# Reordering the VectorE step of the first (text cross-attention) layer: softmax first, block-diagonal keys one unit ahead

A Trainium2 kernel in raw Bass, reviewed for correctness before it was run.

## The reference

~~~python
import numpy as np
import jax
import jax.numpy as jnp
def _softmax(x, axis=-1):
    return jax.nn.softmax(x, axis=axis)
def _gelu(x):
    return jax.nn.gelu(x, approximate=True)
def _silu(x):
    return jax.nn.silu(x)
def _sigmoid(x):
    return jax.nn.sigmoid(x)
def _layernorm(x, axis=-1, eps=1e-05):
    m = jnp.mean(x, axis=axis, keepdims=True)
    v = jnp.var(x, axis=axis, keepdims=True)
    return (x - m) / jnp.sqrt(v + eps)
def _scatter_add(tgt, idx, src, axis=0):
    return tgt.at[idx].add(src)
def _segment_sum(src, seg, n):
    return jax.ops.segment_sum(src, seg, n)
kernel_name = 'mk_xattn_seq_d2_seqx_r8_c1c2a3'
def setup_inputs(seed: int=0):
    np.random.seed(seed)
    _w = jnp.asarray
    def _rec_inputs():
        import jax
        import jax.numpy as jnp
        _rk = jax.random.key(seed)
        x = -0.0001108 + 0.9999 * jax.random.normal(jax.random.fold_in(_rk, 1), (128, 64, 160), jnp.float32)
        _lenS = 64 - jax.random.randint(jax.random.fold_in(_rk, 7), (128,), 0, max(1, 64 // 4) + 1, jnp.int32)
        _lenS2 = 64 - jax.random.randint(jax.random.fold_in(_rk, 8), (128,), 0, max(1, 64 // 4) + 1, jnp.int32)
        _ctx_2048P = jax.random.normal(jax.random.fold_in(_rk, 11), (128, 16, 256), jnp.float32)
        _ctx_2048c = jax.random.dirichlet(jax.random.fold_in(_rk, 511), 0.3 * jnp.ones((16,), jnp.float32), (128, 64))
        _ctx_2048t = jnp.einsum('bsk,bkd->bsd', _ctx_2048c, _ctx_2048P)
        _ctx_2048t = _ctx_2048t * jax.lax.rsqrt(jnp.mean(jnp.square(_ctx_2048t)) + 1e-12) * 0.953939
        ctx_2048 = -0.000395056 + 1.00006 * (_ctx_2048t + 0.3 * jax.random.normal(jax.random.fold_in(_rk, 611), (128, 64, 256), jnp.float32))
        return (x, ctx_2048)
    x, ctx_2048 = _rec_inputs()
    def _L0_xattn_setup():
        import jax, jax.numpy as jnp
        import numpy as np
        NUM_HEADS = 20
        TEXT_LEN = 77
        IP_SCALE = 1.0
        def _attend(q, k, v, sm_scale):
            scores = jnp.einsum('bhsd,bhld->bhsl', q, k) * sm_scale
            probs = jax.nn.softmax(scores, axis=-1)
            return jnp.einsum('bhsl,bhld->bhsd', probs, v)
        def _split_heads(x, h):
            b, s, c = x.shape
            return x.reshape(b, s, h, c // h).transpose(0, 2, 1, 3)
        def _merge_heads(x):
            b, h, s, d = x.shape
            return x.transpose(0, 2, 1, 3).reshape(b, s, h * d)
        key = jax.random.key(seed)
        ks = jax.random.split(key, 8)
        B, S, C, CC, L = (8, 512, 160, 256, TEXT_LEN + 4)
        sd_q = 1.0 / np.sqrt(C)
        sd_kv = 1.0 / np.sqrt(CC)
        return {'hidden_states': jax.random.normal(ks[0], (B, S, C), jnp.float32), 'encoder_hidden_states': jax.random.normal(ks[1], (B, L, CC), jnp.float32), 'Wq': jax.random.normal(ks[2], (C, C), jnp.float32) * sd_q, 'Wk': jax.random.normal(ks[3], (C, CC), jnp.float32) * sd_kv, 'Wv': jax.random.normal(ks[4], (C, CC), jnp.float32) * sd_kv, 'Wk_ip': jax.random.normal(ks[5], (C, CC), jnp.float32) * sd_kv, 'Wv_ip': jax.random.normal(ks[6], (C, CC), jnp.float32) * sd_kv, 'Wo': jax.random.normal(ks[7], (C, C), jnp.float32) * sd_q, 'bo': jnp.zeros((C,), jnp.float32)}
    _L0_xattn_all = _L0_xattn_setup()
    _L0_xattn_in = {k: v for k, v in _L0_xattn_all.items() if k in ('Wq', 'Wk', 'Wv', 'Wk_ip', 'Wv_ip', 'Wo', 'bo')}
    del _L0_xattn_all
    def _L1_xattn_setup():
        import jax, jax.numpy as jnp
        import numpy as np
        DIM = 160
        HEADS = 20
        DHEAD = 64
        CTX_DIM = 256
        INNER = HEADS * DHEAD
        FF_INNER = 4 * DIM
        SCALE = DHEAD ** (-0.5)
        EPS = 1e-05
        def _layer_norm(x, g, b):
            m = jnp.mean(x, axis=-1, keepdims=True)
            v = jnp.mean(jnp.square(x - m), axis=-1, keepdims=True)
            return (x - m) * jax.lax.rsqrt(v + EPS) * g + b
        def _attention(x, ctx, wq, wk, wv, wo, bo):
            B, N, _ = x.shape
            M = ctx.shape[1]
            q = (x @ wq).reshape(B, N, HEADS, DHEAD).transpose(0, 2, 1, 3)
            k = (ctx @ wk).reshape(B, M, HEADS, DHEAD).transpose(0, 2, 1, 3)
            v = (ctx @ wv).reshape(B, M, HEADS, DHEAD).transpose(0, 2, 1, 3)
            sim = jnp.einsum('bhid,bhjd->bhij', q, k) * SCALE
            attn = jax.nn.softmax(sim, axis=-1)
            out = jnp.einsum('bhij,bhjd->bhid', attn, v)
            out = out.transpose(0, 2, 1, 3).reshape(B, N, INNER)
            return out @ wo + bo
        def _geglu_ff(x, w1, b1, w2, b2):
            h = x @ w1 + b1
            a, gate = jnp.split(h, 2, axis=-1)
            return a * jax.nn.gelu(gate, approximate=False) @ w2 + b2
        key = jax.random.key(seed)
        ks = jax.random.split(key, 16)
        s = 0.02
        d = {'x': jax.random.normal(ks[0], (2, 256, DIM), jnp.float32), 'context': jax.random.normal(ks[1], (2, 77, CTX_DIM), jnp.float32), 'a1_wq': jax.random.normal(ks[2], (DIM, INNER), jnp.float32) * s, 'a1_wk': jax.random.normal(ks[3], (DIM, INNER), jnp.float32) * s, 'a1_wv': jax.random.normal(ks[4], (DIM, INNER), jnp.float32) * s, 'a1_wo': jax.random.normal(ks[5], (INNER, DIM), jnp.float32) * s, 'a1_bo': jnp.zeros((DIM,), jnp.float32), 'a2_wq': jax.random.normal(ks[6], (DIM, INNER), jnp.float32) * s, 'a2_wk': jax.random.normal(ks[7], (CTX_DIM, INNER), jnp.float32) * s, 'a2_wv': jax.random.normal(ks[8], (CTX_DIM, INNER), jnp.float32) * s, 'a2_wo': jax.random.normal(ks[9], (INNER, DIM), jnp.float32) * s, 'a2_bo': jnp.zeros((DIM,), jnp.float32), 'ff_w1': jax.random.normal(ks[10], (DIM, 2 * FF_INNER), jnp.float32) * s, 'ff_b1': jnp.zeros((2 * FF_INNER,), jnp.float32), 'ff_w2': jax.random.normal(ks[11], (FF_INNER, DIM), jnp.float32) * s, 'ff_b2': jnp.zeros((DIM,), jnp.float32), 'ln1_g': jnp.ones((DIM,), jnp.float32), 'ln1_b': jnp.zeros((DIM,), jnp.float32), 'ln2_g': jnp.ones((DIM,), jnp.float32), 'ln2_b': jnp.zeros((DIM,), jnp.float32), 'ln3_g': jnp.ones((DIM,), jnp.float32), 'ln3_b': jnp.zeros((DIM,), jnp.float32)}
        return d
    _L1_xattn_all = _L1_xattn_setup()
    _L1_xattn_in = {k: v for k, v in _L1_xattn_all.items() if k in ('a1_wq', 'a1_wk', 'a1_wv', 'a1_wo', 'a1_bo', 'a2_wq', 'a2_wk', 'a2_wv', 'a2_wo', 'a2_bo', 'ff_w1', 'ff_b1', 'ff_w2', 'ff_b2', 'ln1_g', 'ln1_b', 'ln2_g', 'ln2_b', 'ln3_g', 'ln3_b')}
    del _L1_xattn_all
    return {'x': x, 'ctx_2048': ctx_2048, 'L0_xattn_Wq': _L0_xattn_in['Wq'], 'L0_xattn_Wk': _L0_xattn_in['Wk'], 'L0_xattn_Wv': _L0_xattn_in['Wv'], 'L0_xattn_Wk_ip': _L0_xattn_in['Wk_ip'], 'L0_xattn_Wv_ip': _L0_xattn_in['Wv_ip'], 'L0_xattn_Wo': _L0_xattn_in['Wo'], 'L0_xattn_bo': _L0_xattn_in['bo'], 'L1_xattn_a1_wq': _L1_xattn_in['a1_wq'], 'L1_xattn_a1_wk': _L1_xattn_in['a1_wk'], 'L1_xattn_a1_wv': _L1_xattn_in['a1_wv'], 'L1_xattn_a1_wo': _L1_xattn_in['a1_wo'], 'L1_xattn_a1_bo': _L1_xattn_in['a1_bo'], 'L1_xattn_a2_wq': _L1_xattn_in['a2_wq'], 'L1_xattn_a2_wk': _L1_xattn_in['a2_wk'], 'L1_xattn_a2_wv': _L1_xattn_in['a2_wv'], 'L1_xattn_a2_wo': _L1_xattn_in['a2_wo'], 'L1_xattn_a2_bo': _L1_xattn_in['a2_bo'], 'L1_xattn_ff_w1': _L1_xattn_in['ff_w1'], 'L1_xattn_ff_b1': _L1_xattn_in['ff_b1'], 'L1_xattn_ff_w2': _L1_xattn_in['ff_w2'], 'L1_xattn_ff_b2': _L1_xattn_in['ff_b2'], 'L1_xattn_ln1_g': _L1_xattn_in['ln1_g'], 'L1_xattn_ln1_b': _L1_xattn_in['ln1_b'], 'L1_xattn_ln2_g': _L1_xattn_in['ln2_g'], 'L1_xattn_ln2_b': _L1_xattn_in['ln2_b'], 'L1_xattn_ln3_g': _L1_xattn_in['ln3_g'], 'L1_xattn_ln3_b': _L1_xattn_in['ln3_b']}
def reference(x, ctx_2048, L0_xattn_Wq, L0_xattn_Wk, L0_xattn_Wv, L0_xattn_Wk_ip, L0_xattn_Wv_ip, L0_xattn_Wo, L0_xattn_bo, L1_xattn_a1_wq, L1_xattn_a1_wk, L1_xattn_a1_wv, L1_xattn_a1_wo, L1_xattn_a1_bo, L1_xattn_a2_wq, L1_xattn_a2_wk, L1_xattn_a2_wv, L1_xattn_a2_wo, L1_xattn_a2_bo, L1_xattn_ff_w1, L1_xattn_ff_b1, L1_xattn_ff_w2, L1_xattn_ff_b2, L1_xattn_ln1_g, L1_xattn_ln1_b, L1_xattn_ln2_g, L1_xattn_ln2_b, L1_xattn_ln3_g, L1_xattn_ln3_b):
    import jax
    import jax.numpy as jnp
    def _L0_xattn_ref(hidden_states, encoder_hidden_states, Wq, Wk, Wv, Wk_ip, Wv_ip, Wo, bo):
        import jax, jax.numpy as jnp
        import numpy as np
        NUM_HEADS = 20
        TEXT_LEN = 77
        IP_SCALE = 1.0
        def _attend(q, k, v, sm_scale):
            scores = jnp.einsum('bhsd,bhld->bhsl', q, k) * sm_scale
            probs = jax.nn.softmax(scores, axis=-1)
            return jnp.einsum('bhsl,bhld->bhsd', probs, v)
        def _split_heads(x, h):
            b, s, c = x.shape
            return x.reshape(b, s, h, c // h).transpose(0, 2, 1, 3)
        def _merge_heads(x):
            b, h, s, d = x.shape
            return x.transpose(0, 2, 1, 3).reshape(b, s, h * d)
        residual = hidden_states
        B, S, C = hidden_states.shape
        H = NUM_HEADS
        D = C // H
        sm_scale = 1.0 / jnp.sqrt(jnp.asarray(D, hidden_states.dtype))
        text = encoder_hidden_states[:, :TEXT_LEN, :]
        ip = encoder_hidden_states[:, TEXT_LEN:, :]
        q = _split_heads(hidden_states @ Wq.T, H)
        k = _split_heads(text @ Wk.T, H)
        v = _split_heads(text @ Wv.T, H)
        out_text = _merge_heads(_attend(q, k, v, sm_scale))
        k_ip = _split_heads(ip @ Wk_ip.T, H)
        v_ip = _split_heads(ip @ Wv_ip.T, H)
        out_ip = _merge_heads(_attend(q, k_ip, v_ip, sm_scale))
        out = out_text + IP_SCALE * out_ip
        out = out @ Wo.T + bo
        return out + residual
    def _L1_xattn_ref(x, context, a1_wq, a1_wk, a1_wv, a1_wo, a1_bo, a2_wq, a2_wk, a2_wv, a2_wo, a2_bo, ff_w1, ff_b1, ff_w2, ff_b2, ln1_g, ln1_b, ln2_g, ln2_b, ln3_g, ln3_b):
        import jax, jax.numpy as jnp
        import numpy as np
        DIM = 160
        HEADS = 20
        DHEAD = 64
        CTX_DIM = 256
        INNER = HEADS * DHEAD
        FF_INNER = 4 * DIM
        SCALE = DHEAD ** (-0.5)
        EPS = 1e-05
        def _layer_norm(x, g, b):
            m = jnp.mean(x, axis=-1, keepdims=True)
            v = jnp.mean(jnp.square(x - m), axis=-1, keepdims=True)
            return (x - m) * jax.lax.rsqrt(v + EPS) * g + b
        def _attention(x, ctx, wq, wk, wv, wo, bo):
            B, N, _ = x.shape
            M = ctx.shape[1]
            q = (x @ wq).reshape(B, N, HEADS, DHEAD).transpose(0, 2, 1, 3)
            k = (ctx @ wk).reshape(B, M, HEADS, DHEAD).transpose(0, 2, 1, 3)
            v = (ctx @ wv).reshape(B, M, HEADS, DHEAD).transpose(0, 2, 1, 3)
            sim = jnp.einsum('bhid,bhjd->bhij', q, k) * SCALE
            attn = jax.nn.softmax(sim, axis=-1)
            out = jnp.einsum('bhij,bhjd->bhid', attn, v)
            out = out.transpose(0, 2, 1, 3).reshape(B, N, INNER)
            return out @ wo + bo
        def _geglu_ff(x, w1, b1, w2, b2):
            h = x @ w1 + b1
            a, gate = jnp.split(h, 2, axis=-1)
            return a * jax.nn.gelu(gate, approximate=False) @ w2 + b2
        n = _layer_norm(x, ln1_g, ln1_b)
        x = x + _attention(n, n, a1_wq, a1_wk, a1_wv, a1_wo, a1_bo)
        n = _layer_norm(x, ln2_g, ln2_b)
        x = x + _attention(n, context, a2_wq, a2_wk, a2_wv, a2_wo, a2_bo)
        x = _geglu_ff(_layer_norm(x, ln3_g, ln3_b), ff_w1, ff_b1, ff_w2, ff_b2) + x
        return x
    x = _L0_xattn_ref(x, ctx_2048, L0_xattn_Wq, L0_xattn_Wk, L0_xattn_Wv, L0_xattn_Wk_ip, L0_xattn_Wv_ip, L0_xattn_Wo, L0_xattn_bo)
    x = _L1_xattn_ref(x, ctx_2048, L1_xattn_a1_wq, L1_xattn_a1_wk, L1_xattn_a1_wv, L1_xattn_a1_wo, L1_xattn_a1_bo, L1_xattn_a2_wq, L1_xattn_a2_wk, L1_xattn_a2_wv, L1_xattn_a2_wo, L1_xattn_a2_bo, L1_xattn_ff_w1, L1_xattn_ff_b1, L1_xattn_ff_w2, L1_xattn_ff_b2, L1_xattn_ln1_g, L1_xattn_ln1_b, L1_xattn_ln2_g, L1_xattn_ln2_b, L1_xattn_ln3_g, L1_xattn_ln3_b)
    return x
_drawn_inputs = setup_inputs
def setup_inputs(seed=0):
    import zlib
    import numpy as np
    out = dict(_drawn_inputs(seed))
    spreads = {'L0_xattn_bo': (0.0, 0.1),
     'L1_xattn_a1_bo': (0.0, 0.1),
     'L1_xattn_a2_bo': (0.0, 0.1),
     'L1_xattn_ff_b1': (0.0, 0.8),
     'L1_xattn_ff_b2': (0.0, 0.1),
     'L1_xattn_ln1_g': (1.0, 0.6),
     'L1_xattn_ln1_b': (0.0, 0.477),
     'L1_xattn_ln2_g': (1.0, 0.6),
     'L1_xattn_ln2_b': (0.0, 0.8),
     'L1_xattn_ln3_g': (1.0, 0.6),
     'L1_xattn_ln3_b': (0.0, 0.8)}
    factors = {'L1_xattn_a1_wq': 8.0,
     'L1_xattn_a1_wk': 8.0,
     'L1_xattn_a2_wq': 8.0,
     'L1_xattn_a2_wk': 8.0,
     'L1_xattn_ff_w1': 3.279,
     'L1_xattn_ff_w2': 3.234}
    for name, (base, spread) in spreads.items():
        noise = np.random.default_rng([zlib.crc32(name.encode()), seed]).standard_normal(out[name].shape)
        drawn = base * np.exp(spread * noise) if base else spread * noise
        out[name] = jnp.asarray(drawn.astype(out[name].dtype))
    for name, factor in factors.items():
        out[name] = (out[name] * factor).astype(out[name].dtype)
    return out
~~~

## The kernel before

This version passed the check below.

Parts that the change does not touch are left out, as marked.

~~~python
from contextlib import ExitStack
import numpy as np
from concourse import mybir
import concourse.bass as bass
F32 = mybir.dt.float32
F32R = mybir.dt.float32r
ALU = mybir.AluOpType
ACT = mybir.ActivationFunctionType
AX = mybir.AxisListType
P = 128
SEQS, SEQ, DIM, CTX = 128, 64, 160, 256
TOKENS = SEQS * SEQ
TILES = 4
GROUP = TILES * P
GROUPS = TOKENS // GROUP
REM = DIM - P
COPIES = P // REM
HEADS = 20
INNER = HEADS * 64
UNITS = 10
BLOCKS = 8
EPS = 1e-5
FF = 640
FF_CHUNKS = FF // P
# ... lines 25 to 35 left out
class Loads:
    def __init__(self, nc):
        self.staged = [nc.alloc_semaphore(f"w_staged{i}") for i in range(2)]
        self.rounded = nc.alloc_semaphore("w_rounded")
        self.split = nc.alloc_semaphore("w_split")
        self.loaded = nc.alloc_semaphore("w_loaded")
        self.arrivals, self.jobs, self.plain = [0, 0], 0, 0
def split_weights(nc, tag, loads, jobs, plain):
    with ExitStack() as ctx:
        width = max(w for _, w, _, _ in jobs)
        stage = [ctx.enter_context(nc.sbuf_tensor(f"{tag}_stage{i}", [P, width], F32)) for i in range(2)]
# ... lines 47 to 87 left out
class Softmax:
    def __init__(self, nc, ctx, tag):
        def sem(name):
            return nc.alloc_semaphore(f"{tag}_{name}")
        def sb(name, shape):
            return ctx.enter_context(nc.sbuf_tensor(f"{tag}_{name}", shape, F32))
        def pb(name):
            return ctx.enter_context(nc.psum_tensor(f"{tag}_{name}", [P, 512], F32))
# ... lines 96 to 121 left out
    def constants(self, dve):
# ... lines 123 to 125 left out
        dve.wait_ge(self.set, 4)
    def maximum_and_shift(self, dve, g, u):
        r, s = u % 2, self.scores[u % 2][:].rearrange("p (k j) -> p k j", j=64)
        g2, u2 = back(g, u, 2)
# ... lines 130 to 136 left out
        dve.tensor_tensor(self.e[r][:], s, self.top[:, r, :].unsqueeze(2).broadcast_to([P, BLOCKS, 64]),
                          ALU.subtract).then_inc(self.shifted, 1)
    def sum_and_invert(self, dve, g, u):
        r = u % 2
        g2, u2 = back(g, u, 2)
        dve.wait_ge(self.exped, g * UNITS + u + 1)
        dve.tensor_reduce(self.total[:, r, :], self.e[r][:], axis=AX.X, op=ALU.add).then_inc(self.summed, 1)
        dve.wait_ge(self.summed, g * UNITS + u + 1)
        dve.reciprocal(self.inverse[:, r, :], self.total[:, r, :]).then_inc(self.inverted, 1)
# ... lines 146 to 192 left out
class Norm:
    def __init__(self, nc, ctx, tag):
        def sem(name):
            return nc.alloc_semaphore(f"{tag}_{name}")
        def sb(name, shape, dt=F32):
            return ctx.enter_context(nc.sbuf_tensor(f"{tag}_{name}", shape, dt))
# ... lines 199 to 254 left out
    def inverse_root(self, pool, g):
        pool.wait_ge(self.var, TILES * (g + 1))
        if real(g - 1):
            pool.wait_ge(self.hatted, TILES * g)
        pool.tensor_tensor(self.rstd[:], self.mv[:, :, 1], self.eps[:], ALU.add).then_inc(self.veps, 1)
        pool.wait_ge(self.veps, g + 1)
        pool.tensor_tensor(self.rstd[:], self.rstd[:], self.power[:], ALU.pow).then_inc(self.root, 1)
# ... lines 262 to 269 left out
    def affine(self, pool, g):
# ... lines 271 to 276 left out
        pool.tensor_tensor(self.n[:, :, 0:P], self.hat[:, :, 0:P],
                           self.shift[:, 0:P].unsqueeze(1).broadcast_to([P, TILES, P]), ALU.add)\
            .then_inc(self.ready, 1)
        pool.tensor_tensor(self.n[:, :, P:2 * P].rearrange("p t (c r) -> p t c r", c=COPIES),
                           self.hat[:, :, P:DIM].unsqueeze(2).broadcast_to([P, TILES, COPIES, REM]),
                           self.shift[:, P:DIM].unsqueeze(1).unsqueeze(1).broadcast_to([P, TILES, COPIES, REM]),
                           ALU.add).then_inc(self.ready, 1)
    def transpose(self, pe, identity, banks, g, part):
        pe.wait_ge(self.ready, 2 * g + 2)
# ... lines 286 to 299 left out
    def residual(self, pool, g):
        pool.wait_ge(self.again, 16 * (g + 1))
        pool.tensor_tensor(self.xr[:], self.xr[:], self.bias[:].unsqueeze(1).broadcast_to([P, TILES, DIM]),
                           ALU.add).then_inc(self.resid, 1)
    def add(self, dve, bank, g, t):
        dve.wait_ge(self.multiplied, TILES * g + t + 1)
        if t == 0:
            dve.wait_ge(self.resid, g + 1)
            if real(g - 1):
                dve.wait_ge(self.stored, 16 * g)
        dve.tensor_tensor(self.xo[:, t, :], bank[:, 0:DIM], self.xr[:, t, :], ALU.add).then_inc(self.added, 1)
def attention(nc, tag, loads, x_dram, ctx_dram, out_dram, identity, wq, wk, wv, wo, bo, gain, shift):
    cross = ctx_dram is not None
    x_in = x_dram.rearrange("(g t p) c -> g p t c", t=TILES, p=P)
    x_out = out_dram.rearrange("(g t p) c -> g p t c", t=TILES, p=P)
    with ExitStack() as ctx:
        def sem(name):
            return nc.alloc_semaphore(f"{tag}_{name}")
        def sb(name, shape, dt=F32):
            return ctx.enter_context(nc.sbuf_tensor(f"{tag}_{name}", shape, dt))
# ... lines 320 to 461 left out
        def _(dve):
            sm.constants(dve)
            def body(g, front, tail, ahead):
# ... lines 465 to 469 left out
                for s in range(UNITS):
                    if front if s >= 1 else tail:
                        sm.maximum_and_shift(dve, *back(g, s, 1))
                    if s == 0 and front:
                        for part in range(2):
# ... lines 475 to 482 left out
                    if s == 4 and tail:
                        ln.add(dve, sm.y, g - 1, 0)
                    if front:
                        g2, u2 = back(g, s, 2)
# ... lines 487 to 494 left out
                    if s == 4 and tail:
                        ln.add(dve, sm.y, g - 1, 1)
                        ln.add(dve, sm.y, g - 1, 2)
                    if front if s >= 1 else tail:
                        sm.sum_and_invert(dve, *back(g, s, 1))
                    if s > 0 and (front if s >= 3 else tail):
                        sm.copy_b(dve, *back(g, s, 3))
                    if s == 4 and tail:
                        ln.add(dve, sm.y, g - 1, 3)
                    if ahead and s in (5, 6):
                        for t in (2 * (s - 5), 2 * (s - 5) + 1):
# ... lines 506 to 649 left out
def feed_forward(nc, tag, loads, x_dram, out_dram, identity, w1, b1, w2, b2, gain, shift):
    x_in = x_dram.rearrange("(g t p) c -> g p t c", t=TILES, p=P)
    x_out = out_dram.rearrange("(g t p) c -> g p t c", t=TILES, p=P)
    with ExitStack() as ctx:
        def sem(name):
            return nc.alloc_semaphore(f"{tag}_{name}")
        def sb(name, shape, dt=F32):
            return ctx.enter_context(nc.sbuf_tensor(f"{tag}_{name}", shape, dt))
        def pb(name):
            return ctx.enter_context(nc.psum_tensor(f"{tag}_{name}", [P, 512], F32))
# ... lines 660 to 720 left out
        def _(dve):
            def body(g, front, tail, ahead):
# ... lines 723 to 730 left out
                if tail:
                    for t in range(TILES):
                        ln.add(dve, psy[t % 2], g - 1, t)
                for j in range(FF_CHUNKS):
                    if front:
                        dve.wait_ge(gelued, g * FF_CHUNKS + j + 1)
                        dve.wait_ge(a_out, g * FF_CHUNKS + j + 1)
                        dve.scalar_tensor_tensor(hidden[:, j, :], psa[j % 2][:], b1_sb[:, j:j + 1], gate[j % 2][:],
                                                 ALU.add, ALU.mult).then_inc(gated, 1)
                    if ahead and j == 0:
                        for t in range(TILES):
# ... lines 742 to 763 left out
                                             start=j == 0, stop=j == FF_CHUNKS - 1)
                        last.then_inc(ln.multiplied, 1)
                if front:
                    pe.wait_ge(ln.split, 2 * g + 2)
                    for j in range(FF_CHUNKS):
                        g2, j2 = (g, j - 2) if j >= 2 else (g - 1, FF_CHUNKS - 1)
                        for bank, c, done in ((psg[j % 2], FF_CHUNKS + j, g_out), (psa[j % 2], j, a_out)):
                            if real(g2):
                                pe.wait_ge(gated, g2 * FF_CHUNKS + j2 + 1)
                            cols = slice(c * P, (c + 1) * P)
                            parts = [(w_hi, ln.hi[:, 0, :]), (w_lo, ln.hi[:, 0, :]), (w_hi, ln.lo[:]),
                                     (w_rem, ln.hi[:, 1, :])]
                            for n, (w, moving) in enumerate(parts):
                                last = pe.matmul(bank[:], w[:, cols], moving, start=n == 0, stop=n == len(parts) - 1)
                            last.then_inc(done, 1)
            over_groups(pe, body)
def ip_attention(nc, tag, loads, x_dram, ctx_dram, out_dram, identity, mask, wq, wk, wv, wo, bo):
    quads, pair = 5, 2 * P
    x_in = x_dram.rearrange("(g t p) c -> g p t c", t=TILES, p=P)
    ctx_in = ctx_dram.rearrange("(g t p) c -> g p t c", t=TILES, p=P)
    x_out = out_dram.rearrange("(g t p) c -> g p t c", t=TILES, p=P)
    with ExitStack() as ctx:
        def sem(name):
            return nc.alloc_semaphore(f"{tag}_{name}")
        def sb(name, shape, dt=F32):
            return ctx.enter_context(nc.sbuf_tensor(f"{tag}_{name}", shape, dt))
        q_hi, q_lo, q_rem = (sb(f"wq_{n}", [P, 2 * P], F32R) for n in ("hi", "lo", "rem"))
        k_hi, k_lo = sb("wk_hi", [P, 2, 2 * P], F32R), sb("wk_lo", [P, 2, 2 * P], F32R)
        wv_sb = sb("wv", [P, 2, DIM])
        wo_sb = sb("wo", [P, 2, DIM])
        mask_sb = sb("mask", [P, quads, 4])
        bias = sb("bias", [P, DIM])
        jobs = [(wq[0:P, :], 2 * P, q_hi[:], q_lo[:]), (wq[P:DIM, :], 2 * P, q_rem[:], None)] \
            + [(wk[c * P:(c + 1) * P, :], 2 * P, k_hi[:, c, :], k_lo[:, c, :]) for c in range(2)]
        split_weights(nc, tag, loads, jobs, [
            (wv_sb[:], wv.rearrange("(c p) n -> p c n", p=P)), (wo_sb[:], wo.rearrange("(c p) n -> p c n", p=P)),
            (mask_sb[:], mask), (bias[:], row(bo))])
        sm = Softmax(nc, ctx, tag + "_sm")
        x = sb("x", [P, TILES, DIM])
        xn = sb("xn", [P, TILES, 2 * P])
        xr = sb("xr", [P, TILES, DIM])
        xo = sb("xo", [P, TILES, DIM])
        hi, lo = sb("hi", [P, 2, GROUP], F32R), sb("lo", [P, GROUP], F32R)
        c_x = sb("c_x", [P, TILES, CTX])
        c_t = sb("c_t", [P, 2, GROUP])
        c_hi, c_lo = sb("c_hi", [P, 2, GROUP], F32R), sb("c_lo", [P, 2, GROUP], F32R)
        queries = sb("queries", [P, 2, GROUP])
        keys = sb("keys", [P, 2, GROUP])
        diagonal = [sb(f"diagonal{i}", [P, 4, 4, 64]) for i in range(2)]
        values = sb("values", [P, TILES, HEADS, 32])
        outs = sb("outs", [P, 2, GROUP])
        arrived, again, stored, c_arrived = sem("arrived"), sem("again"), sem("stored"), sem("c_arrived")
        spread = sem("spread")
        turned = sem("turned")
        rounded = sem("rounded")
        split = sem("split")
        c_kept = sem("c_kept")
        q_out, q_in = sem("q_out"), sem("q_in")
        k_out, k_in = sem("k_out"), sem("k_in")
        v_out, v_in = sem("v_out"), sem("v_in")
        masked = sem("masked")
        zeros = sem("zeros")
        o_in = sem("o_in")
        resid = sem("resid")
        multiplied, added = sem("multiplied"), sem("added")
        block = ctx.enter_context(nc.Block())
        @block.sync
        def _(sp):
            def load(g):
                if real(g - 1):
                    sp.wait_ge(spread, 2 * g)
                sp.dma_start(x[:], x_in[g]).then_inc(arrived, 16)
                if real(g - 1):
                    sp.wait_ge(turned, 4 * g)
                sp.dma_start(c_x[:], ctx_in[g]).then_inc(c_arrived, 16)
            def body(g, front, tail, ahead):
                if isinstance(g, int) and g == 0:
                    load(0)
                if ahead:
                    load(g + 1)
                if tail:
                    sp.wait_ge(added, TILES * g)
                    sp.dma_start(x_out[g - 1], xo[:]).then_inc(stored, 16)
                if front:
                    if real(g - 1):
                        sp.wait_ge(added, TILES * g)
                    sp.dma_start(xr[:], x_in[g]).then_inc(again, 16)
            over_groups(sp, body)
            sp.wait_ge(stored, 16 * GROUPS)
        @block.gpsimd
        def _(pool):
            pool.memset(values[:], 0.0).then_inc(zeros, 1)
            def body(g, front, tail, ahead):
                for s in range(UNITS):
                    if front if s >= 1 else tail:
                        sm.normalise(pool, *back(g, s, 1))
                    if s == 2 and tail:
                        pool.wait_ge(again, 16 * g)
                        pool.tensor_tensor(xr[:], xr[:], bias[:].unsqueeze(1).broadcast_to([P, TILES, DIM]),
                                           ALU.add).then_inc(resid, 1)
            over_groups(pool, body)
        @block.scalar
        def _(act):
            def spread_x(g):
                act.wait_ge(arrived, 16 * (g + 1))
                if real(g - 1):
                    act.wait_ge(turned, 4 * (g - 1) + 2)
                act.activation(xn[:, :, 0:P], x[:, :, 0:P], ACT.Copy).then_inc(spread, 1)
                act.activation(xn[:, :, P:2 * P].rearrange("p t (c r) -> p t c r", c=COPIES),
                                 x[:, :, P:DIM].unsqueeze(2).broadcast_to([P, TILES, COPIES, REM]), ACT.Copy).then_inc(spread, 1)
            def round_hi(g, part):
                act.wait_ge(turned, 4 * g + part + 1)
                if part < 2:
                    act.activation(hi[:, part, :], sm.proj[part][:], ACT.Copy).then_inc(rounded, 1)
                else:
                    act.activation(c_hi[:, part - 2, :], sm.proj[part - 2][:], ACT.Copy).then_inc(rounded, 1)
                    act.activation(c_t[:, part - 2, :], sm.proj[part - 2][:], ACT.Copy).then_inc(c_kept, 1)
            def body(g, front, tail, ahead):
                if isinstance(g, int) and g == 0:
                    spread_x(0)
                    for part in range(4):
                        round_hi(0, part)
                for s in range(UNITS):
                    if s == 5 and ahead:
                        spread_x(g + 1)
                    if s == 0 and front:
                        for c in range(2):
                            act.wait_ge(q_out, 2 * g + c + 1)
                            if real(g - 1):
                                act.wait_ge(sm.scored, g * UNITS)
                            act.activation(queries[:, c, :], sm.proj[c][:], ACT.Copy).then_inc(q_in, 1)
                        for c in range(2):
                            act.wait_ge(k_out, 2 * g + c + 1)
                            if real(g - 1):
                                act.wait_ge(masked, g * UNITS)
                            act.activation(keys[:, c, :], sm.proj[c][:], ACT.Copy).then_inc(k_in, 1)
                    if front if s >= 3 else tail:
                        sm.copy_both(act, *back(g, s, 3))
                    if s in (8, 9) and ahead:
                        round_hi(g + 1, 2 * (s - 8))
                        round_hi(g + 1, 2 * (s - 8) + 1)
                    if front if s >= 1 else tail:
                        sm.exponential(act, *back(g, s, 1), 8 ** -0.5)
                    for at, there, tp in ((8, front, 0), (3, tail, 1)):
                        if s == at and there:
                            go = g if tp == 0 else g - 1
                            act.wait_ge(sm.valued, go * UNITS + 5 * tp + 5)
                            if tp == 0 and real(g - 1):
                                act.wait_ge(multiplied, TILES * g)
                            act.activation(outs[:, :, tp * pair:(tp + 1) * pair],
                                           sm.out[:].rearrange("p (c n) -> p c n", c=2), ACT.Copy).then_inc(o_in, 1)
            over_groups(act, body)
        @block.vector
        def _(dve):
            sm.constants(dve)
            def diagonal_keys(g, u):
                tp, q = divmod(u, quads)
                g2, u2 = back(g, u, 2)
                if u == 0:
                    dve.wait_ge(k_in, 2 * g + 2)
                if real(g2):
                    dve.wait_ge(sm.scored, g2 * UNITS + u2 + 1)
                seqs = keys[:, q // 4, tp * pair:(tp + 1) * pair].rearrange("p (b j) -> p b j", j=64)
                dve.tensor_tensor(diagonal[u % 2][:], seqs.unsqueeze(2).broadcast_to([P, 4, 4, 64]),
                                  mask_sb[:, q, :].unsqueeze(1).unsqueeze(3).broadcast_to([P, 4, 4, 64]),
                                  ALU.mult).then_inc(masked, 1)
            def rest_lo(g, part):
                dve.wait_ge(rounded, 4 * g + part + 1)
                if part == 0:
                    dve.tensor_tensor(lo[:], sm.proj[0][:], hi[:, 0, :].bitcast(F32), ALU.subtract).then_inc(split, 1)
                elif part == 1:
                    dve.tensor_tensor(hi[64:P, 1, :], sm.proj[1][64:P, :], hi[64:P, 1, :].bitcast(F32),
                                      ALU.subtract).then_inc(split, 1)
                else:
                    dve.wait_ge(c_kept, 2 * g + part - 1)
                    dve.tensor_tensor(c_lo[:, part - 2, :], sm.proj[part - 2][:],
                                      c_hi[:, part - 2, :].bitcast(F32), ALU.subtract).then_inc(split, 1)
            def values_in(g, tp):
                dve.wait_ge(v_out, 2 * g + tp + 1)
                if isinstance(g, int) and g == 0:
                    dve.wait_ge(zeros, 1)
                else:
                    dve.wait_ge(sm.valued, g * UNITS)
                for h in range(4):
                    last = dve.tensor_copy(
                        values[:, 2 * tp:2 * tp + 2, h::4, 8 * h:8 * h + 8],
                        sm.proj[tp][:, 0:2 * DIM].rearrange("p (t q h d) -> p t q h d", t=2, h=4, d=8)[:, :, :, h, :])
                    last.then_inc(v_in, 1)
            def add(g, t):
                dve.wait_ge(multiplied, TILES * g + t + 1)
                if t == 0:
                    dve.wait_ge(resid, g + 1)
                    if real(g - 1):
                        dve.wait_ge(stored, 16 * g)
                dve.tensor_tensor(xo[:, t, :], sm.y[:, 0:DIM], xr[:, t, :], ALU.add).then_inc(added, 1)
            def body(g, front, tail, ahead):
                if isinstance(g, int) and g == 0:
                    for part in range(4):
                        rest_lo(0, part)
                for s in range(UNITS):
                    if s == 0 and tail:
                        sm.maximum_and_shift(dve, g - 1, UNITS - 1)
                    if s in (4, 5) and tail:
                        add(g - 1, 2 * (s - 4))
                    if s == 0 and tail:
                        sm.sum_and_invert(dve, g - 1, UNITS - 1)
                    if front:
                        diagonal_keys(g, s)
                    if s in (4, 5) and tail:
                        add(g - 1, 2 * (s - 4) + 1)
                    if s in (8, 9) and ahead:
                        rest_lo(g + 1, 2 * (s - 8))
                        rest_lo(g + 1, 2 * (s - 8) + 1)
                    if s >= 1 and front:
                        sm.maximum_and_shift(dve, g, s - 1)
                    if s == 3 and front:
                        values_in(g, 0)
                        values_in(g, 1)
                    if s >= 1 and front:
                        sm.sum_and_invert(dve, g, s - 1)
            over_groups(dve, body)
        @block.tensor
        def _(pe):
            def turn(g, part):
                bank = sm.proj[part % 2]
                if part < 2:
                    pe.wait_ge(spread, 2 * g + 2)
                    if real(g - 1):
                        pe.wait_ge(v_in, 8 * g)
                else:
                    pe.wait_ge(c_arrived, 16 * (g + 1))
                    pe.wait_ge(split, 4 * g + part - 1)
                for t in range(TILES):
                    cols = slice((part % 2) * P, (part % 2 + 1) * P)
                    source = xn[:, t, cols] if part < 2 else c_x[:, t, cols]
                    last = pe.transpose(bank[:, t * P:(t + 1) * P], source, identity[:])
                last.then_inc(turned, 1)
            def project_queries_and_keys(g):
                for c in range(2):
                    cols = slice(c * P, (c + 1) * P)
                    pe.wait_ge(split, 4 * g + 3 + c)
                    parts = [(q_hi, hi[:, 0, :]), (q_lo, hi[:, 0, :]), (q_hi, lo[:]), (q_rem, hi[:, 1, :])]
                    for n, (w, moving) in enumerate(parts):
                        last = pe.matmul(sm.proj[c][:], w[:, cols], moving, start=n == 0, stop=n == len(parts) - 1)
                    last.then_inc(q_out, 1)
                for c in range(2):
                    cols = slice(c * P, (c + 1) * P)
                    pe.wait_ge(q_in, 2 * g + c + 1)
                    parts = [(w[:, k, cols], m[:, k, :]) for w, m in ((k_hi, c_hi), (k_lo, c_hi), (k_hi, c_lo))
                             for k in range(2)]
                    for n, (w, moving) in enumerate(parts):
                        last = pe.matmul(sm.proj[c][:], w, moving, start=n == 0, stop=n == len(parts) - 1)
                    last.then_inc(k_out, 1)
            def project_values(g):
                for tp in range(2):
                    pe.wait_ge(k_in, 2 * g + tp + 1)
                    for i in range(2):
                        t = 2 * tp + i
                        for c in range(2):
                            last = pe.matmul(sm.proj[tp][:, i * DIM:(i + 1) * DIM], c_t[:, c, t * P:(t + 1) * P],
                                             wv_sb[:, c, :], start=c == 0, stop=c == 1)
                    last.then_inc(v_out, 1)
            def score(g, u):
                tp, q = divmod(u, quads)
                g2, u2 = back(g, u, 2)
                pe.wait_ge(q_in, 2 * g + 2)
                pe.wait_ge(masked, g * UNITS + u + 1)
                if real(g2):
                    pe.wait_ge(sm.shifted, g2 * UNITS + u2 + 1)
                for i in range(2):
                    for b in range(2):
                        first = (2 * tp + i) * P + b * 64
                        last = pe.matmul(sm.scores[u % 2][b * 64:(b + 1) * 64, i * 256:(i + 1) * 256],
                                         queries[:, q // 4, first:first + 64],
                                         diagonal[u % 2][:, 2 * i + b, :, :], start=True, stop=True)
                last.then_inc(sm.scored, 1)
            def times_values(g, u):
                tp, q = divmod(u, quads)
                pe.wait_ge(sm.copied_a, g * UNITS + u + 1)
                pe.wait_ge(sm.copied_b, g * UNITS + u + 1)
                if u == 0:
                    pe.wait_ge(v_in, 8 * (g + 1))
                if q == 0 and (tp == 1 or real(g - 1)):
                    pe.wait_ge(o_in, 2 * g + tp)
                col = 0 if q < 4 else pair
                for i in range(2):
                    for h in range(4):
                        head = 4 * h + q if q < 4 else 16 + h
                        last = pe.matmul(sm.out[32 * h:32 * h + 32, col + i * P:col + (i + 1) * P],
                                         values[:, 2 * tp + i, head, :], sm.probT[u % 2][:, 4 * i + h, :],
                                         start=q in (0, 4) and i == 0, stop=q >= 3, skip_group_check=True)
                last.then_inc(sm.valued, 1)
            def project_out(g, t):
                pe.wait_ge(o_in, 2 * g + 2)
                if t > 0 or real(g - 1):
                    pe.wait_ge(added, TILES * g + t)
                for c in range(2):
                    last = pe.matmul(sm.y[:, 0:DIM], outs[:, c, t * P:(t + 1) * P], wo_sb[:, c, :],
                                     start=c == 0, stop=c == 1)
                last.then_inc(multiplied, 1)
            def body(g, front, tail, ahead):
                if isinstance(g, int) and g == 0:
                    for part in range(4):
                        turn(0, part)
                for s in range(UNITS):
                    if s == 0 and tail:
                        score(g - 1, UNITS - 1)
                    if s == 0 and front:
                        project_queries_and_keys(g)
                    if front if s >= 3 else tail:
                        sm.transpose(pe, identity, *back(g, s, 3))
                    if s in (8, 9) and ahead:
                        turn(g + 1, 2 * (s - 8))
                        turn(g + 1, 2 * (s - 8) + 1)
                    if s in (4, 5) and tail:
                        project_out(g - 1, 2 * (s - 4))
                    if front if s >= 4 else tail:
                        times_values(*back(g, s, 4))
                    if s in (4, 5) and tail:
                        project_out(g - 1, 2 * (s - 4) + 1)
                    if s >= 1 and front:
                        score(g, s - 1)
                    if s == 3 and front:
                        project_values(g)
            over_groups(pe, body)
def build(nc, a, out):
    with ExitStack() as ctx:
        identity = ctx.enter_context(nc.sbuf_tensor("identity_sb", [P, P], F32))
        ready = nc.alloc_semaphore("identity_ready")
        loads = Loads(nc)
        x1, x2, x3 = (nc.dram_tensor(f"x{n}", [TOKENS, DIM], F32).ap() for n in (1, 2, 3))
        with nc.Block() as block:
            @block.sync
            def _(sp):
                sp.dma_start(identity[:], a["identity"]).then_inc(ready, 16)
                sp.wait_ge(ready, 16)
        ip_attention(nc, "ip", loads, a["x"], a["ctx"], x1, identity, a["mask"],
                     a["ip_wq"], a["ip_wk"], a["ip_wv"], a["ip_wo"], a["ip_bo"])
        attention(nc, "self", loads, x1, None, x2, identity, a["a1_wq"], a["a1_wk"], a["a1_wv"], a["a1_wo"], a["a1_bo"],
                  a["ln1_g"], a["ln1_b"])
        attention(nc, "cross", loads, x2, a["ctx"], x3, identity, a["a2_wq"], a["a2_wk"], a["a2_wv"], a["a2_wo"], a["a2_bo"],
                  a["ln2_g"], a["ln2_b"])
        feed_forward(nc, "ff", loads, x3, out, identity, a["ff_w1"], a["ff_b1"], a["ff_w2"], a["ff_b2"],
                     a["ln3_g"], a["ln3_b"])
def layout(inputs):
    def padded(w, rows, cols):
        out = np.zeros((rows, cols), w.dtype)
        out[:w.shape[0], :w.shape[1]] = w
        return out
    get = {k: np.asarray(v) for k, v in inputs.items()}
    a = {"x": get["x"].reshape(TOKENS, DIM), "ctx": get["ctx_2048"].reshape(TOKENS, CTX)}
    a["ip_wq"] = padded(get["L0_xattn_Wq"].T, DIM, 2 * P)
    a["ip_wk"] = padded(get["L0_xattn_Wk"].T, CTX, 2 * P)
    a["ip_wv"] = get["L0_xattn_Wv"].T
    wo = get["L0_xattn_Wo"].T
    a["ip_wo"] = padded(wo[:P], 2 * P, DIM)
    for h in range(4):
        a["ip_wo"][P + 40 * h:P + 40 * h + 8] = wo[P + 8 * h:P + 8 * h + 8]
    a["ip_bo"] = get["L0_xattn_bo"]
    for n in ("a1_wq", "a1_wk", "a1_wv", "a1_wo", "a1_bo", "a2_wq", "a2_wk", "a2_wv", "a2_wo", "a2_bo",
              "ff_w1", "ff_w2", "ff_b2", "ln1_g", "ln1_b", "ln2_g", "ln2_b", "ln3_g", "ln3_b"):
        a[n] = get["L1_xattn_" + n]
    a["ff_b1"] = get["L1_xattn_ff_b1"].reshape(2 * FF_CHUNKS, P).T
    a["identity"] = np.eye(P, dtype=np.float32)
    head = np.stack([4 * np.arange(4) + q for q in range(4)] + [np.arange(4)])
    a["mask"] = (np.arange(P)[:, None, None] // 8 == head).astype(np.float32)
    return {k: np.ascontiguousarray(v) for k, v in a.items()}
def kernel(**inputs):
    import concourse.bacc as bacc
    from concourse.bass_utils import run_bass_kernel_spmd
    nc = bacc.Bacc("TRN2", target_bir_lowering=False, num_devices=1)
    arrays = {f"in_{k}": v for k, v in layout(inputs).items()}
    a = {k[3:]: nc.dram_tensor(k, v.shape, mybir.dt.from_np(v.dtype), kind="ExternalInput").ap()
         for k, v in arrays.items()}
    out = nc.dram_tensor("out", [TOKENS, DIM], F32, kind="ExternalOutput").ap()
    build(nc, a, out)
    got = run_bass_kernel_spmd(nc, [arrays], core_ids=[0])
    return got.results[0]["out"].reshape(SEQS, SEQ, DIM)
~~~

## The change

The change reorders the VectorE work in each unit step of `ip_attention`, so that the softmax's maximum and shift for the newest scores come first and ScalarE's exponential can start sooner. The masked block-diagonal keys are built one unit further ahead: units 0 and 1 at step 0, then unit `s + 1` at step `s`, so TensorE finds its operand ready. The residual adds, the rounding remainders and the value copies fill the gaps around the softmax, which brings the step closer to the order that `attention` already uses.

~~~diff
--- before.py
+++ after.py
@@ -960,28 +960,27 @@
                 if isinstance(g, int) and g == 0:
                     for part in range(4):
                         rest_lo(0, part)
                 for s in range(UNITS):
-                    if s == 0 and tail:
-                        sm.maximum_and_shift(dve, g - 1, UNITS - 1)
+                    if front if s >= 1 else tail:
+                        sm.maximum_and_shift(dve, *back(g, s, 1))
                     if s in (4, 5) and tail:
                         add(g - 1, 2 * (s - 4))
-                    if s == 0 and tail:
-                        sm.sum_and_invert(dve, g - 1, UNITS - 1)
-                    if front:
-                        diagonal_keys(g, s)
-                    if s in (4, 5) and tail:
-                        add(g - 1, 2 * (s - 4) + 1)
                     if s in (8, 9) and ahead:
                         rest_lo(g + 1, 2 * (s - 8))
                         rest_lo(g + 1, 2 * (s - 8) + 1)
-                    if s >= 1 and front:
-                        sm.maximum_and_shift(dve, g, s - 1)
+                    if 1 <= s < 9 and front:
+                        diagonal_keys(g, s + 1)
+                    if front if s >= 1 else tail:
+                        sm.sum_and_invert(dve, *back(g, s, 1))
+                    if s == 0 and front:
+                        diagonal_keys(g, 0)
+                        diagonal_keys(g, 1)
                     if s == 3 and front:
                         values_in(g, 0)
                         values_in(g, 1)
-                    if s >= 1 and front:
-                        sm.sum_and_invert(dve, g, s - 1)
+                    if s in (4, 5) and tail:
+                        add(g - 1, 2 * (s - 4) + 1)
             over_groups(dve, body)
         @block.tensor
         def _(pe):
             def turn(g, part):
~~~

## The check

The check is the build for the chip, then a run in the instruction-level simulator with its race detector on. The run must end, and the outputs must be finite and agree with the reference within bounds. The ways it can end:

A. it passes
B. a data race: two accesses to the same memory (SBUF, PSUM or DRAM) that nothing orders, a PSUM bank conflict among them
C. a semaphore race: a wait that different increments can meet, or an increment or clear that is not ordered with a wait and can change what the wait sees
D. deadlock or hang: instructions wait on each other for ever, whether the build finds the cycle, the simulator stops, or the run times out
E. NaN or inf turns up in an output or on the way
F. wrong values: finite, but they differ from the reference by more than the check allows
G. a read of memory that was never written or still holds another tile's data, or an access out of bounds
H. the build refuses the kernel: no space, an operand or instruction that the hardware rules do not allow, or a check of the builder such as low-precision accumulation
I. the chip stops the program with an error

## The review, before the run

Only the VectorE body of `ip_attention` changes. The TensorE, ScalarE and GpSimd bodies keep their order, so the main risk is a new circular wait between the VectorE queue and the other in-order queues.

**Diagonal keys, counts.** Units 0 and 1 are built at step 0, and `1 <= s < 9` gives units 2 to 9. That is ten `masked` increments per group, in unit order, as before. `score` waits for `g * UNITS + u + 1`. ScalarE's rewrite of `keys` waits for `masked >= g * UNITS`, reached at step 8 of the previous group. Safe.

**Diagonal keys, reuse.** `diagonal[u % 2]` is overwritten only after `scored` of unit `u - 2`. At step `s`, `diagonal_keys(g, s + 1)` needs `scored` of unit `s - 1`, which the preceding `maximum_and_shift` must already have awaited. At step 0, units 0 and 1 need the previous group's units 8 and 9, both already scored. Safe.

**Softmax order.** Maximum(u), sum(u), maximum(u+1) keep their relative order, so `shifted`, `summed` and `inverted` count as before. `score(g, u)` waits on `shifted` of unit `u - 2`, which is earlier on VectorE. Safe.

**Step 0 with a tail.** `maximum_and_shift(g-1, 9)` needs `score(g-1, 9)`, the first TensorE item of that step. `diagonal_keys(g, 0)` needs `k_in`, which comes from the projections and ScalarE and from nothing later on VectorE. Safe.

**Step 3.** TensorE runs `times_values(g-1, 9)`, `score(g, 2)`, then `project_values(g)`. VectorE now does maximum(2), diagonal(4), sum(2), then the values. `times_values(g, 0)` at step 4 needs `v_in` from step 3. Safe.

**Steps 8 and 9.** `turn(g+1, 0..1)` precedes `score(g, 7)` on TensorE and needs `v_in` from step 3. `rest_lo` follows the maximum. `turn(g+1, 2)` and `turn(g+1, 3)` at step 9 need the `split` counts that step 8 gives. Safe.

**Steps 4 and 5 with a tail: the least trusted place.** TensorE's order at step 4 is `project_out(g-1, 0)`, `times_values(g, 0)`, `project_out(g-1, 1)`, `score(g, 3)`. The one bank `sm.y` serves all four output tiles, so `project_out` has `pe.wait_ge(added, TILES * g + t)`. For group 0, tile 1, that is `added >= 1`.

The only instruction that brings `added` to 1 is `add(0, 0)` on VectorE. In the old order it was the first item of step 4. Now the step opens with `sm.maximum_and_shift(dve, *back(g, s, 1))`, which at `g = 1, s = 4` is unit 3 of group 1. It reads `self.scores[1]`, so it has to wait for `score(1, 3)`, that is `scored >= 1 * 10 + 3 + 1 = 14`. The wait itself lies in the omitted lines, but the earlier version could not have been free of races without it.

The waits close a cycle:
- VectorE waits for `scored >= 14` before it can issue `add(0, 0)`.
- `score(1, 3)` stands behind `project_out(0, 1)` in TensorE's queue.
- `project_out(0, 1)` waits for `added >= 1`, which only `add(0, 0)` gives.

ScalarE and GpSimd cannot break it, since neither increments `scored` or `added`. The Trainium skill's PSUM page says matmuls start and complete in program order, so `score(1, 3)` cannot pass the blocked projection.

Group 0 has no tail, so its adds and projections are absent and it runs through. The drain has no front, so its steps 4 and 5 carry no maximum. Every group with both is caught, first at group 1. `attention` also puts the maximum before its add, but its TensorE order is not shown and lends this one no support.

**Numerics, shapes, memory.** The operations and operands are unchanged. No new buffer, bank or instruction form appears, so a build refusal or wrong values have little to stand on. No access loses its wait, and groups before the stall show no new race.

Chances: A 2%, B 1%, C 1%, D 94%, E 0.3%, F 0.7%, G 0.3%, H 0.5%, I 0.2%.

Forecast: D

## The result

The version deadlocked.

~~~text
DeadlockException: Deadlock detected!
simulate(): machine quiescent with 14 timeline(s) still parked — deadlock:
  core 0 I-1145: parked on SemWait { wait: SyncWait { sync_type: semaphore, id: 106, ant_name: Some("ip_sm_scored"), wait_mode: sem_ge_imm, wait_value: Some(14), wait_reg: None }, receive_overhead_ns: 11 }
  core 0 I-136: parked on SemWait { wait: SyncWait { sync_type: semaphore, id: 139, ant_name: Some("ip_added"), wait_mode: sem_ge_imm, wait_value: Some(4), wait_reg: None }, receive_overhead_ns: 0 }
  core 0 I-2157: parked on DeviceAcquire { device: Engine { engine: PE, component: WAIT_STAGE }, role: OTHER, parts: DeviceParts { mask: 65535, mode: 0 } }
  core 0 I-2157: parked on SemWait { wait: SyncWait { sync_type: semaphore, id: 139, ant_name: Some("ip_added"), wait_mode: sem_ge_imm, wait_value: Some(1), wait_reg: None }, receive_overhead_ns: 29 }
  core 0 I-2158: parked on DeviceAcquire { device: Engine { engine: PE, component: WAIT_STAGE }, role: OTHER, parts: DeviceParts { mask: 65535, mode: 0 } }
  core 0 I-2161: parked on DeviceAcquire { device: Engine { engine: PE, component: WAIT_STAGE }, role: OTHER, parts: DeviceParts { mask: 65535, mode: 0 } }
  core 0 I-230: parked on SemWait { wait: SyncWait { sync_type: semaphore, id: 112, ant_name: Some("ip_sm_factored"), wait_mode: sem_ge_imm, wait_value: Some(14), wait_reg: None }, receive_overhead_ns: 8 }
  core 0 I-513: parked on SemWait { wait: SyncWait { sync_type: semaphore, id: 108, ant_name: Some("ip_sm_shifted"), wait_mode: sem_ge_imm, wait_value: Some(14), wait_reg: None }, receive_overhead_ns: 8 }
  core 0 I-515: parked on DeviceAcquire { device: Engine { engine: Activation, component: WAIT_STAGE }, role: OTHER, parts: DeviceParts { mask: 65535, mode: 0 } }
  Core 0: DVE waits for PE, PE waits for DVE.
  The program has branches, so an instruction said to be still to come may never run.
  Core 0: DVE is stuck at I-1145 (EventSemaphore, just before kernel.py:133): ip_sm_scored (Sem106) is 13 and must be >= 14. PE I-2165 (Matmult, kernel.py:1035) would add 1, but comes 6 instructions after I-2157, where PE is stuck; 26 more instructions would add to it.
  Core 0: PE is stuck at I-2157 (Matmult, kernel.py:1060): ip_added (Sem139) is 0 and must be >= 1. DVE I-1152 (TensorTensor, kernel.py:958) would add 1, but comes 5 instructions after I-1145, where DVE is stuck; 15 more instructions would add to it.
[cut]
~~~

## The repair

A later version passed the same check. Against the failing version:

~~~diff
--- before.py
+++ after.py
@@ -955,22 +955,22 @@
                     dve.wait_ge(resid, g + 1)
                     if real(g - 1):
                         dve.wait_ge(stored, 16 * g)
                 dve.tensor_tensor(xo[:, t, :], sm.y[:, 0:DIM], xr[:, t, :], ALU.add).then_inc(added, 1)
             def body(g, front, tail, ahead):
                 if isinstance(g, int) and g == 0:
                     for part in range(4):
                         rest_lo(0, part)
                 for s in range(UNITS):
+                    if s in (4, 5) and tail:
+                        add(g - 1, 2 * (s - 4))
                     if front if s >= 1 else tail:
                         sm.maximum_and_shift(dve, *back(g, s, 1))
-                    if s in (4, 5) and tail:
-                        add(g - 1, 2 * (s - 4))
                     if s in (8, 9) and ahead:
                         rest_lo(g + 1, 2 * (s - 8))
                         rest_lo(g + 1, 2 * (s - 8) + 1)
                     if 1 <= s < 9 and front:
                         diagonal_keys(g, s + 1)
                     if front if s >= 1 else tail:
                         sm.sum_and_invert(dve, *back(g, s, 1))
                     if s == 0 and front:
                         diagonal_keys(g, 0)
~~~

## Why

**The fault.** At step 4, the VectorE body of `ip_attention` places an instruction that waits on TensorE ahead of the one that TensorE is waiting for:

- `sm.maximum_and_shift(dve, *back(g, s, 1))` now opens every step.
- `add(g - 1, 2 * (s - 4))`, for steps 4 and 5, comes after it.

In the version before, steps 1 and later called the maximum as `sm.maximum_and_shift(dve, g, s - 1)`, after both adds of steps 4 and 5.

**The two queues in code order, with g = 1 and s = 4.**

VectorE:
1. `maximum_and_shift(1, 3)`, which waits for the scores of unit 3. That is `scored` at 1 * 10 + 3 + 1 = 14.
2. `add(0, 0)`, which gives the first increment of `added`.

TensorE, after `sm.transpose` of unit 1:
1. `project_out(0, 0)`, with no `added` wait for tile 0 of group 0, so `multiplied` can reach 1.
2. `times_values(1, 0)`.
3. `project_out(0, 1)`, which waits at `pe.wait_ge(added, TILES * g + t)`, here 4 * 0 + 1 = 1.
4. `score(1, 3)`, which would raise `scored` to 14.

The wait on `added` is needed, because all four tiles of a group go through the one bank `sm.y`. VectorE's holder, `score(1, 3)`, comes after TensorE's waiter. TensorE's holder, `add(0, 0)`, comes after VectorE's waiter. Neither queue can move.

**The message fits these numbers.** VectorE is parked "just before kernel.py:133", with `ip_sm_scored` at 13 and needing 14. The 13 is ten units of group 0 plus units 0, 1 and 2 of group 1. TensorE is parked with `ip_added` at 0 and needing 1. That value can only be group 0, tile 1, since 4 * g + t = 1 has no other solution. The tool places each missing increment later in the other engine's queue, and sums it up as "DVE waits for PE, PE waits for DVE".

The other semaphore waits that the message prints fit the cycle. `ip_sm_shifted` at 14 and `ip_sm_factored` at 14 belong to later stages of the softmax. `ip_added` at 4 is SyncE's `sp.wait_ge(added, TILES * g)` before it stores group 0.

**Step 5 has the same shape.** `maximum_and_shift(1, 4)` stands before `add(0, 2)`, while `project_out(0, 3)`, which needs `added >= 3`, stands before `score(1, 4)`. The run stopped before reaching it. An edit for step 4 alone would leave this cycle in place (not run).

**The repair.** It moves the two lines `if s in (4, 5) and tail:` and `add(g - 1, 2 * (s - 4))` above the maximum, and does nothing else. `add(0, 0)` now needs only `multiplied >= 1` and `resid >= 1`. The first comes from `project_out(0, 0)`. The second is issued by GpSimd at step 2. The parked wait for `factored` at 14, which by elimination is GpSimd's, belongs to unit 3 if `factored` counts units as `scored` does, and so lies later. With `added` at 1, `project_out(0, 1)` runs, then `score(1, 3)`, then the maximum.

Step 5 follows the same way. `project_out(0, 2)` needs `added >= 2`, given by the second add at the end of VectorE's step 4. Then `add(0, 2)` releases `project_out(0, 3)` ahead of `score(1, 4)`.

This is a cure: no wait is dropped, and the cycle is gone from the program order. The rest of the failing change is still in the version that passed: the diagonal keys one unit ahead, the second add at the end of the step, and the maximum before the rounding remainders. None of it caused the deadlock.

**Not settled.** The wait lines inside `maximum_and_shift` are left out, so the tool's line number and value stand in for them. The runs say nothing about whether the new order is faster.

## On a chip

It would hang on a chip as well, though this was not run on one: the cycle lies in the program's own semaphore waits, not in a rule of the checker. The Trainium skill's TensorE page says that only weight loads may be pulled ahead while matmuls keep program order, and that VectorE's queue is strict FIFO, so neither blocked queue could step past its wait.

## The review in hindsight

The forecast was right. The deciding step was to write out TensorE's order at step 4 as `project_out(g-1, 0)`, `times_values(g, 0)`, `project_out(g-1, 1)`, `score(g, 3)`, to set VectorE's new order beside it, and to put numbers on both waits. The predicted values, `scored >= 14` and `added >= 1`, are the ones the tool printed.

The review also inferred the wait in the left-out lines of `maximum_and_shift` from the reads of `self.scores[1]`, and the tool confirmed that wait. It rightly refused to take `attention`, where the maximum also precedes an add, as support while its TensorE order was not shown.

One small gap: the heading says "Steps 4 and 5", but only step 4 is worked out. Step 5 holds the same cycle with tile 3 and unit 4, and a repair has to cover both.

## What to carry to other kernels

When instructions are reordered on one engine by hand, write the per-step order of its partner engine beside the new order and check each wait against what now stands in front of the instruction that releases it. Look first where several outputs pass through one PSUM bank, because the producer's second use waits for the consumer's first evacuation. A wait for work that the producer issues after that second use must not be placed ahead of that evacuation. Check every step that repeats the pattern, since a run stops at the first one.
